# A change to a kernel

A Trainium2 kernel in Tile for eight cores. Each change is traced through the code before it is run; then its result is given, and at the end why.

## The inputs

From the reference program:

~~~python
kernel_name = 'mk_adaln_ffn_d1_seqx_r8_67c5cd'
~~~

The reference program's inputs, by name, type and shape, before any split over the cores:

~~~text
x: bfloat16 [64, 32, 512]
cond_512: bfloat16 [64, 64]
L0_cond_weights: bfloat16 [4, 32, 32, 3]
L0_cond_biases: bfloat16 [4, 32]
L0_cond_mod_w: bfloat16 [4, 32, 64]
L0_cond_mod_b: bfloat16 [4, 32]
L0_ffn_lora_A: bfloat16 [8, 16, 512]
L0_ffn_lora_B: bfloat16 [8, 512, 16]
L0_ffn_W: bfloat16 [512, 512]
L0_ffn_bias: bfloat16 [512]
L0_ffn_lora_weights: bfloat16 [8]
~~~

## The kernel

This version passes the check below.

~~~python
import numpy as np
import ml_dtypes
from concourse import mybir
from concourse.libnrt import (TRN2_NUM_CORES_PER_NODE, PhysicalAddress,
                              get_dma_mask_from_physical, logical_to_physical_core_id)
BF = mybir.dt.bfloat16
F32 = mybir.dt.float32
NODE = TRN2_NUM_CORES_PER_NODE
ALU = mybir.AluOpType
ACTF = mybir.ActivationFunctionType
EPS = 1e-8 * 288.0
BLUR = (0.125, 0.375, 0.375, 0.125)
def input_shard_spec():
    sh = ("core_a", "core_b", "hbm")
    return {"x": (sh, None, None), "cond_512": (sh, None)}
def bc(ap, axis, n):
    v = ap.unsqueeze(axis)
    shape = list(v.shape)
    shape[axis] = n
    return v.broadcast_to(shape)
def _consts():
    e32 = np.eye(32)
    ca = np.zeros((4, 32, 8, 32))
    for m in range(8):
        for k in range(3):
            if 0 <= m - k < 4:
                ca[k, :, m, :] = BLUR[m - k] * e32
    cu = np.zeros((4, 32, 2, 3, 32))
    for p in range(2):
        for i in range(3):
            for k in range(3):
                j = k - p - 1 + 2 * i
                if 0 <= j < 4:
                    cu[k, :, p, i, :] = 2 * BLUR[j] * e32
    sel = np.zeros((128, 3, 112))
    delta = np.zeros((128, 8))
    for s in range(8):
        for t in range(3):
            sel[t, 0, t * 8 + s] = 1
            sel[125 + t, 1, 40 + t * 8 + s] = 1
        sel[3:, 0, 96 + s] = 1
        sel[:125, 1, 96 + s] = 1
        sel[:, 2, 96 + s] = 1
    for r in range(112):
        delta[r, r % 8] = 1
    pat = np.zeros((128, 44))
    pat[:, 0:20] = 2.0
    pat[:, 0] = pat[:, 19] = 1.75
    pat[:, 22] = 2.0
    pat[:, 24:40] = 1.0
    pat[:, 42] = 1.0
    bfl = ml_dtypes.bfloat16
    early = np.concatenate([ca.reshape(128, 256), cu.reshape(128, 192), pat], 1).astype(bfl)
    late = np.concatenate([sel.reshape(128, 336), delta], 1).astype(bfl)
    return early, late
def kernel(tc, ins, outs):
    nc = tc.nc
    x, style, out = ins["x"], ins["cond_512"], outs[0]
    cw, cbias = ins["L0_cond_weights"], ins["L0_cond_biases"]
    mw, mb = ins["L0_cond_mod_w"], ins["L0_cond_mod_b"]
    lA, lB = ins["L0_ffn_lora_A"], ins["L0_ffn_lora_B"]
    W, fbias, lw = ins["L0_ffn_W"], ins["L0_ffn_bias"], ins["L0_ffn_lora_weights"]
    np_early, np_late = _consts()
    NE, NL = np_early.shape[1], np_late.shape[1]
    d_early = nc.inline_tensor(np_early, name="k_early")
    d_late = nc.inline_tensor(np_late, name="k_late")
    outr = out.rearrange("(b s) c l -> (s c) b l", s=4)
    V, SC, G, PE, SP = nc.vector, nc.scalar, nc.gpsimd, nc.tensor, nc.sync
    with tc.sbuf_pool(name="sb", bufs=1) as sb, tc.psum_pool(name="ps", bufs=1) as pp:
        ps = [pp.tile([128, 512], F32, name=f"ps{i}") for i in range(8)]
        def T(name, shape, dt=BF):
            return sb.tile(shape, dt, name=name)
        def flat(ap):
            return ap.rearrange("p a s -> p (a s)")
        wl = T("wl", [128, 32, 3])
        mwn = T("mwn", [128, 64])
        styn = T("styn", [8, 64])
        mwT = T("mwT", [65, 4, 4, 32])
        styT = T("styT", [65, 8])
        early = T("early", [128, NE])
        late = T("late", [128, NL])
        xed = T("xed", [32, 8, 14])
        xst = T("xst", [96, 8, 518])
        wn = T("wn", [128, 4, 512])
        an = T("an", [128, 512])
        bn = T("bn", [128, 8, 4, 16])
        lwc = T("lwc", [128, 1])
        bcol = T("bcol", [32, 4])
        xn = T("xn", [128, 2, 512])
        mine = T("mine", [128, 2, 512])
        identt = T("identt", [128, 128])
        onesq = T("onesq", [128, 128])
        ident = identt[:]
        i32 = identt[0:32, 0:32]
        ca = early[0:96, 0:256]
        cu = early[0:96, 256:448].rearrange("p (q i m) -> p q i m", q=2, i=3)
        pat1, pat2 = early[0:32, 448:471], early[0:32, 472:492]
        epsc = T("epsc", [128, 2], F32)
        r2 = T("r2", [128, 8, 32])
        r0 = T("r0", [128, 7, 32])
        r1 = T("r1", [128, 10, 32])
        xe = T("xe", [32, 16, 8])
        y0 = T("y0", [32, 16, 8])
        zt = T("zt", [32, 24, 8])
        wq = T("wq", [32, 2, 16, 8])
        lmask = T("lmask", [128, 2, 2], F32)
        wt = T("wt", [96, 128])
        wtsq = T("wtsq", [96, 4, 4, 32])
        s32 = T("s32", [128, 4, 8], F32)
        s2 = T("s2", [128, 4, 8])
        sq = T("sq", [128, 4, 8], F32)
        d2 = T("d2", [128, 8], F32)
        g3 = T("g3", [128, 8], F32)
        g2 = T("g2", [128, 8], F32)
        g1 = T("g1", [128, 8], F32)
        sq10 = T("sq10", [128, 8], F32)
        E = T("E", [96, 2, 3, 4, 32])
        As = T("As", [128, 2, 2, 4, 32])
        Ap = T("Ap", [128, 2, 2, 4, 32])
        Bp = T("Bp", [128, 2, 2, 4, 32])
        Dp = T("Dp", [128, 2, 2, 4, 32])
        fw = T("fw", [32, 384])
        fu = T("fu", [32, 192])
        bf32 = T("bf32", [32, 4], F32)
        bq = T("bq", [32, 5, 8])
        sb1 = T("sb1", [32, 8], F32)
        be1 = T("be1", [32, 23, 8], F32)
        bq2 = T("bq2", [32, 20, 8])
        b3p = T("b3p", [32, 12, 8])
        tmp2 = T("tmp2", [32, 23, 8], F32)
        S = T("S", [112, 8, 32])
        SF = T("SF", [112, 512])
        lw2 = T("lw2", [128, 1], F32)
        FT = T("FT", [128, 4, 512])
        bo = T("bo", [128, 4, 128])
        bT = T("bT", [128, 512])
        q3c = T("q3c", [128, 2], F32)
        d3c = T("d3c", [128, 2], F32)
        yT = T("yT", [128, 2, 4, 128])
        wz = T("wz", [128, 128])
        pw, pq = ps[0], ps[1]
        ch = [ps[2], ps[3]]
        xr = x.rearrange("s c l -> c s l")
        Wr = W.rearrange("(b o) l -> o b l", o=128)
        def rr(t, b, n=4):
            return flat(t[:, b:b + n, :])
        def sc4(g, h, m):
            return bc(bc(g[:, 4 * h:4 * h + 4], 1, m), 3, 32)
        def msv(P, m):
            return P.rearrange("p (m s o) -> p m s o", m=m, s=4)
        def warm(n):
            for _ in range(n):
                PE.matmul(out=ps[7][:, 0:128], lhsT=wz[:], rhs=wz[:], start=True, stop=True)
        def ld_xst(h):
            for j in range(3):
                SP.dma_start(out=xst[32 * j:32 * j + 32, 4 * h:4 * h + 4, 4 - j:516 - j], in_=xr[:, 4 * h:4 * h + 4, :])
        def loads():
            V.memset(xst[:, :, 0:4], 0.0)
            V.memset(xst[:, :, 514:518], 0.0)
            SP.dma_start(out=mwn[:], in_=mw.rearrange("l c d -> (l c) d"))
            SP.dma_start(out=flat(wl[:]), in_=cw.rearrange("l o c k -> (l o) (c k)"))
            SP.dma_start(out=styn[:], in_=style[:, :])
            SP.dma_start(out=mwT[64:65], in_=bc(mb[:, :].unsqueeze(0), 2, 4))
            SP.dma_start(out=early[:], in_=d_early[:, :])
            SP.dma_start(out=bcol[:], in_=cbias.rearrange("l c -> c l"), allow_slow_non_contiguous=True)
            SP.dma_start(out=wn[:, :, 0:256], in_=Wr[:, :, 0:256])
            SP.dma_start(out=bn[:].rearrange("p n q r -> p n (q r)"), in_=lB.rearrange("n (p q) r -> p n (q r)", q=4))
            SP.dma_start(out=lwc[:], in_=bc(lw[:], 1, 16), allow_slow_non_contiguous=True)
            SP.dma_start(out=wn[:, :, 256:512], in_=Wr[:, :, 256:512])
            SP.dma_start(out=an[:], in_=lA.rearrange("n r l -> (n r) l"))
            ld_xst(0)
            SP.dma_start(out=late[:], in_=d_late[:, :])
            SP.dma_start(out=SF[104:112, :], in_=fbias[:].partition_broadcast(8))
            ld_xst(1)
            SP.dma_start(out=xn[:], in_=x.rearrange("(b s) c l -> (s c) b l", s=4))
        def early_consts():
            V.memset(wz[:], 0.0)
            V.memset(onesq[:], 1.0)
            V.memset(epsc[:], EPS)
            V.memset(styT[:], 1.0)
            SC.activation(epsc[:, 1:2], epsc[:, 0:1], ACTF.Sqrt)
            G.affine_select(out=identt[:], in_=onesq[:], pattern=[[-1, 128]], compare_op=ALU.is_equal, fill=0.0,
                            base=0, channel_multiplier=1)
            V.memset(r2[:], 0.0)
            V.memset(r0[:], 0.0)
            V.memset(r1[:], 0.0)
            G.dma_start(out=xed[:, :, 0:7], in_=xr[:, :, 0:7], allow_slow_non_contiguous=True)
            G.dma_start(out=xed[:, :, 7:14], in_=xr[:, :, 505:512], allow_slow_non_contiguous=True)
            V.memset(xe[:], 0.0)
            V.memset(y0[:], 0.0)
            V.memset(zt[:], 0.0)
            V.memset(wq[:], 0.0)
            V.memset(lmask[:], 1.0)
            V.memset(lmask[0:3, 0, 0:1], 0.0)
            V.memset(lmask[:, 1, 1:2], 0.0)
            V.memset(lmask[0:125, 1, 1:2], 1.0)
        def style_a():
            for i, P, eng in ((0, ps[1], V.tensor_copy), (1, ps[3], SC.copy)):
                PE.matmul(out=P[0:64, 0:64], lhsT=mwn[:], rhs=ident[:, 64 * i:64 * i + 64], start=True, stop=True)
                eng(mwT[0:64, 2 * i:2 * i + 2], bc(P[0:64, 0:64].rearrange("p (l c) -> p l c", l=2), 2, 4))
        def style_b():
            PE.matmul(out=ps[2][0:64, 0:8], lhsT=styn[:], rhs=ident[0:8, 0:8], start=True, stop=True)
            V.tensor_copy(styT[0:64, :], ps[2][0:64, 0:8])
        def wtrans():
            for k in range(3):
                PE.matmul(out=pw[32 * k:32 * k + 32, 0:128], lhsT=wl[:, :, k], rhs=ident, start=True, stop=True)
            V.tensor_copy(wt[:], pw[0:96, 0:128])
            SC.activation(wtsq[:], bc(wt[:].rearrange("p (l c) -> p l c", l=4), 2, 4), ACTF.Square)
        def r2copy():
            for a in range(4):
                V.tensor_copy(r2[32 * a:32 * a + 32, a:a + 3, :], wl[64:96].rearrange("p c k -> p k c"))
        def r0copy():
            for a in range(4):
                G.tensor_copy(r0[32 * a:32 * a + 32, a + 1:a + 4, :], wl[0:32].rearrange("p c k -> p k c"))
        def style_s():
            for l in range(4):
                PE.matmul(out=ps[6][:, 160 + 8 * l:168 + 8 * l], lhsT=mwT[:, l].rearrange("p r c -> p (r c)"), rhs=styT[:],
                          start=True, stop=True)
            SC.activation(flat(s2[:]), ps[6][:, 160:192], ACTF.Square)
            SC.copy(flat(s32[:]), ps[6][:, 160:192])
        def demod():
            for l in range(4):
                PE.matmul(out=pq[:, 192 + 8 * l:200 + 8 * l], lhsT=wtsq[:, l].rearrange("p r c -> p (r c)"),
                          rhs=s2[0:96, l, :], start=True, stop=True)
            SC.activation(flat(sq[:]), pq[:, 192:224], ACTF.Sqrt, bias=epsc[:, 0:1])
            V.reciprocal(d2[:], sq[:, 2])
        def g21():
            G.tensor_tensor(g3[:], s32[:, 3], d2[:], ALU.mult)
            G.tensor_tensor(g2[:], s32[:, 2], s32[:, 1], ALU.mult)
            G.tensor_tensor(sq10[:], sq[:, 1], sq[:, 0], ALU.mult)
        def amat():
            for m in range(2):
                PE.matmul(out=pw[:, 128 + 32 * m:160 + 32 * m], lhsT=ca[:, 128 * m:128 * m + 128],
                          rhs=wt[:, 96:128], start=True, stop=True)
        def r1mat():
            pr = ps[5]
            for a in range(4):
                p, o = ((1, 0), (0, 1), (1, 1), (0, 2))[a]
                for i in range(3):
                    c = 32 * (i + o)
                    PE.matmul(out=pr[32 * a:32 * a + 32, c:c + 32], lhsT=cu[:, p, i, :], rhs=wt[:, 32:64], start=True, stop=True)
            for a in range(4):
                o = (0, 1, 1, 2)[a]
                SC.copy(r1[32 * a:32 * a + 32, 2 + o:5 + o, :], pr[32 * a:32 * a + 32, 32 * o:32 * o + 96].rearrange("p (b o) -> p b o", b=3))
        def fwmat():
            pf = ps[4]
            for m in range(6):
                PE.matmul(out=pf[0:32, 32 * m:32 * m + 32], lhsT=ca[:, 32 * m:32 * m + 32], rhs=wt[:, 96:128],
                          start=True, stop=True)
            for k in range(3):
                PE.matmul(out=pf[0:32, 192 + 64 * k:256 + 64 * k], lhsT=wl[:, :, k],
                          rhs=ident.rearrange("p (l z) -> p l z", l=2)[:, :, 0:32], start=True, stop=True)
            SC.copy(fw[:], pf[0:32, 0:384])
        def w02(l, k):
            c = 192 + 64 * k + 32 * (l == 2)
            return fw[:, c:c + 32]
        U = {(1, 0): 0, (1, 1): 32, (0, 0): 64, (1, 2): 96, (0, 1): 128, (0, 2): 160}
        def uf(p, i):
            return fu[:, U[p, i]:U[p, i] + 32]
        def fumat():
            pf, c = ps[5], 320
            for b in range(4):
                lo, hi = (32 if b == 3 else 0), (32 if b == 0 else 64)
                PE.matmul(out=pf[0:32, c:c + hi - lo], lhsT=r1[:, b + 2, :], rhs=ident[:, lo:hi], start=True, stop=True)
                c += hi - lo
            SC.copy(fu[:], pf[0:32, 320:512])
        pa = pw[:, 128:192].rearrange("p (m o) -> p m o", m=2)
        def asmul(h):
            V.tensor_tensor(As[:, h], bc(pa, 2, 4), sc4(s32[:, 3], h, 2), ALU.mult)
        def apmul(h):
            V.tensor_tensor(Ap[:, h], As[:, h], sc4(d2, h, 2), ALU.mult)
        def bmm(h):
            P, a0, a1 = ch[h], flat(Ap[:, h, 0]), flat(Ap[:, h, 1])
            PE.matmul(out=P[:, 0:128], lhsT=rr(r2, 0), rhs=a0, start=True, stop=True)
            PE.matmul(out=P[:, 128:256], lhsT=rr(r2, 4), rhs=a0, start=True, stop=False)
            PE.matmul(out=P[:, 128:256], lhsT=rr(r2, 0), rhs=a1, start=False, stop=True)
        def bmul(h):
            V.tensor_tensor(Bp[:, h], msv(ch[h][:, 0:256], 2), sc4(g2, h, 2), ALU.mult)
        def dmm(h):
            P, b0, b1 = ch[h], flat(Bp[:, h, 0]), flat(Bp[:, h, 1])
            PE.matmul(out=P[:, 0:128], lhsT=rr(r1, 2), rhs=b0, start=True, stop=False)
            PE.matmul(out=P[:, 0:128], lhsT=rr(r1, 0), rhs=b1, start=False, stop=True)
            PE.matmul(out=P[:, 128:256], lhsT=rr(r1, 6), rhs=b0, start=True, stop=False)
            PE.matmul(out=P[:, 128:256], lhsT=rr(r1, 4), rhs=b1, start=False, stop=True)
        def dmul(h):
            V.tensor_tensor(Dp[:, h], msv(ch[h][:, 0:256], 2), sc4(g1, h, 2), ALU.mult)
        def emm(h):
            P, d0, d1 = ch[h], flat(Dp[:, h, 0]), flat(Dp[:, h, 1])
            PE.matmul(out=P[0:96, 0:128], lhsT=rr(r0, 1, 3), rhs=d0, start=True, stop=True)
            PE.matmul(out=P[0:96, 128:256], lhsT=rr(r0, 4, 3), rhs=d0, start=True, stop=False)
            PE.matmul(out=P[0:96, 128:256], lhsT=rr(r0, 0, 3), rhs=d1, start=False, stop=True)
            PE.matmul(out=P[0:96, 256:384], lhsT=rr(r0, 3, 3), rhs=d1, start=True, stop=True)
        def emul(h):
            V.tensor_tensor(E[:, h], msv(ch[h][0:96, 0:384], 3), sc4(s32[0:96, 0], h, 3), ALU.mult)
        pe, psS = ps[5], ps[5]
        def xemul():
            G.tensor_tensor(xe[:, 1:15], xed[:].rearrange("p s q -> p q s"), bc(s32[0:32, 0], 1, 14), ALU.mult)
        def bias_a():
            G.tensor_copy(bf32[:], bcol[:])
        def bias_b():
            G.tensor_tensor(bq[:, 0:4], sq[0:32], bc(bf32[:], 2, 8), ALU.mult)
            G.tensor_copy(bq[:, 4], sq[0:32, 3])
            G.tensor_tensor(y0[:, 15, :], bq[:, 0], g1[0:32], ALU.mult)
            G.tensor_tensor(sb1[:], s32[0:32, 2], bc(bf32[:, 1], 1, 8), ALU.mult)
        def bias_c():
            G.tensor_tensor(be1[:], bc(sb1[:], 1, 23), bc(pat1, 2, 8), ALU.mult)
            G.tensor_tensor(bq2[:], bc(bq[:, 2], 1, 20), bc(pat2, 2, 8), ALU.mult)
            G.tensor_copy(b3p[:], bc(bq[:, 3], 1, 12))
        def d3col():
            for q in range(4):
                G.tensor_copy(q3c[32 * q:32 * q + 32], sq[32 * q:32 * q + 32, 3].rearrange("p (h s) -> p h s", h=2)[:, :, q])
        def edge0():
            o = pe[0:32, 0:96]
            PE.matmul(out=o, lhsT=i32, rhs=bc(bq[:, 0], 1, 12), start=True, stop=False)
            for k in range(3):
                PE.matmul(out=o.rearrange("p (w u s) -> p w u s", w=2, s=8), lhsT=w02(0, k),
                          rhs=xe[:].rearrange("p (w u) s -> p w u s", w=2)[:, :, k:k + 6, :], start=False, stop=(k == 2))
        def edge0m():
            V.tensor_tensor(y0[:, 1:13], pe[0:32, 0:96].rearrange("p (u s) -> p u s", s=8), bc(g1[0:32], 1, 12), ALU.mult)
        pz = pe[0:32, 128:128 + 184].rearrange("p (z s) -> p z s", s=8)
        def edge1():
            pz5 = pe[0:32, 128:128 + 160].rearrange("p (w u q s) -> p w u q s", w=2, u=5, q=2)
            for p in range(2):
                for i in range(3):
                    rhs = y0[:, 0:14].rearrange("p (w u) s -> p w u s", w=2)[:, :, i:i + 5, :]
                    PE.matmul(out=pz5[:, :, :, p, :], lhsT=uf(p, i), rhs=rhs, start=(i == 0), stop=(i == 2))
            for i in range(3):
                PE.matmul(out=pz[:, 20:23], lhsT=uf(0, i), rhs=y0[:, 13:16], start=(i == 0), stop=(i == 2))
        def edge1m():
            V.tensor_tensor(tmp2[:], pz, bc(g2[0:32], 1, 23), ALU.mult)
            V.tensor_tensor(zt[:, 1:24], tmp2[:], be1[:], ALU.add)
        def edge2():
            o = pe[0:32, 320:480]
            PE.matmul(out=o, lhsT=i32, rhs=flat(bq2[:]), start=True, stop=False)
            for k in range(3):
                rhs = zt[:].rearrange("p (w u) s -> p w u s", w=2)[:, :, k:k + 8, :]
                PE.matmul(out=o[:, 0:128].rearrange("p (w u s) -> p w u s", w=2, s=8), lhsT=w02(2, k), rhs=rhs, start=False, stop=False)
            for k in range(3):
                PE.matmul(out=o[:, 144:152], lhsT=w02(2, k), rhs=zt[:, 23], start=False, stop=(k == 2))
        def edge2m():
            V.tensor_tensor(wq[:, :, 1:11].rearrange("p q h s -> p h q s"),
                            pe[0:32, 320:480].rearrange("p (h q s) -> p h q s", q=2, s=8),
                            bc(bc(g3[0:32], 1, 2), 1, 10), ALU.mult)
        def edge3():
            PE.matmul(out=psS[0:96, 0:32], lhsT=flat(b3p[:]), rhs=i32, start=True, stop=False)
            for m in range(6):
                PE.matmul(out=psS[0:96, 0:32], lhsT=flat(wq[:, m % 2, m // 2:m // 2 + 12]), rhs=fw[:, 32 * m:32 * m + 32],
                          start=False, stop=(m == 5))
            PE.matmul(out=psS[96:112, 0:32], lhsT=flat(bq[:, 3:5]), rhs=i32, start=True, stop=False)
            for m in range(6):
                PE.matmul(out=psS[96:104, 0:32], lhsT=wq[:, 0, 10], rhs=fw[:, 32 * m:32 * m + 32], start=False, stop=(m == 5))
        def smul():
            V.tensor_tensor(S[:], bc(psS[0:112, 0:32], 1, 8), bc(late[0:112, 336:344], 2, 32), ALU.mult)
        def lora_a():
            G.tensor_scalar(lw2[:], lwc[:], 2.0, None, ALU.mult)
        def lora_b():
            SC.copy(bo[:].rearrange("p q (n r) -> p q n r", n=8), bn[:].rearrange("p n q r -> p q n r"))
        def lora_c():
            for q in range(4):
                PE.matmul(out=ps[1][:].rearrange("p (o q) -> p o q", q=4)[:, :, q], lhsT=bo[:, q], rhs=ident, start=True, stop=True)
            SC.activation(bT[:], ps[1][:], ACTF.Copy, scale=lw2[:, 0:1])
        FB = (6, 7, 4, 0)
        def ftr(lb):
            pf = ps[FB[lb]]
            for ob in range(4):
                PE.matmul(out=pf[:, 128 * ob:128 * ob + 128], lhsT=wn[:, ob, 128 * lb:128 * lb + 128], rhs=ident,
                          start=(ob == 0), stop=False, skip_group_check=True)
        def flora(lb):
            PE.matmul(out=ps[FB[lb]][:], lhsT=an[:, 128 * lb:128 * lb + 128], rhs=bT[:], start=False, stop=True, skip_group_check=True)
        def fevac(lb, eng=None):
            (eng or SC.copy)(FT[:, lb], ps[FB[lb]][:])
        def sfmat(lb):
            i = (0, 2, 2, 1)[lb]
            PE.matmul(out=ps[1][0:104, :], lhsT=late[:, 112 * i:112 * i + 104], rhs=FT[:, lb], start=(lb == 0), stop=(lb == 3))
        def sfevac():
            SC.copy(SF[0:104, :], ps[1][0:104, :])
        CB = ((6, 7), (2, 3))
        def conv(h, j):
            P = ps[CB[h][j]]
            for i in range(2):
                lb = 2 * j + i
                for s in range(4):
                    o = P[:, 128 * i + 32 * s:128 * i + 32 * s + 32]
                    for g in range(3):
                        PE.matmul(out=o, lhsT=xst[:, 4 * h + s, 128 * lb + 3 * g:128 * lb + 3 * g + 128],
                                  rhs=E[:, h, g, s, :], start=(i == 0 and s == 0 and g == 0), stop=(g == 2),
                                  skip_group_check=True)
        def yevac(h, j, eng):
            P = ps[CB[h][j]]
            if eng == "D":
                V.tensor_tensor(yT[:, h, 2 * j:2 * j + 2], P[:, 0:256].rearrange("p (b q) -> p b q", b=2),
                                bc(lmask[:, j], 2, 128), ALU.mult)
            else:
                for i in range(2):
                    SC.activation(yT[:, h, 2 * j + i], P[:, 128 * i:128 * i + 128], ACTF.Copy, scale=lmask[:, j, i:i + 1])
        PB = (4, 0)
        def ffn(h, j, last=False):
            PO = ps[PB[h]]
            for lb in (2 * j, 2 * j + 1):
                PE.matmul(out=PO[:], lhsT=yT[:, h, lb], rhs=FT[:, lb], start=(lb == 0), stop=(last and lb == 3))
        def ffn_s(h, last=False):
            PE.matmul(out=ps[PB[h]][:], lhsT=flat(S[:, 4 * h:4 * h + 4]), rhs=SF[:], start=False, stop=last)
        def final(h):
            V.scalar_tensor_tensor(mine[:, h], ps[PB[h]][:], d3c[:, h:h + 1], xn[:, h], ALU.mult, ALU.add)
        ET = mybir.EngineType
        with tc.manual_schedule(engines={ET.PE, ET.DVE, ET.Activation, ET.Pool, ET.SP}):
            loads()
            early_consts()
            warm(15)
            style_a()
            warm(3)
            wtrans()
            style_b()
            warm(3)
            style_s()
            r2copy()
            r0copy()
            bias_a()
            warm(6)
            amat()
            asmul(0)
            asmul(1)
            demod()
            warm(3)
            r1mat()
            xemul()
            g21()
            fwmat()
            ftr(0)
            apmul(0)
            V.reciprocal(g1[:], sq10[:])
            apmul(1)
            bmm(0)
            ftr(1)
            bias_b()
            lora_b()
            lora_a()
            bias_c()
            d3col()
            bmul(0)
            bmm(1)
            bmul(1)
            fumat()
            dmm(0)
            edge0()
            lora_c()
            dmul(0)
            edge0m()
            dmm(1)
            ftr(2)
            dmul(1)
            emm(0)
            ftr(3)
            flora(0)
            fevac(0)
            emul(0)
            emm(1)
            emul(1)
            flora(1)
            fevac(1)
            edge1()
            edge1m()
            conv(0, 0)
            flora(2)
            fevac(2)
            flora(3)
            fevac(3)
            conv(0, 1)
            yevac(0, 0, "D")
            edge2()
            edge2m()
            sfmat(0)
            sfmat(1)
            ffn(0, 0)
            edge3()
            yevac(0, 1, "D")
            smul()
            sfmat(2)
            sfmat(3)
            sfevac()
            V.reciprocal(d3c[:], q3c[:])
            ffn(0, 1)
            conv(1, 0)
            ffn_s(0, True)
            conv(1, 1)
            yevac(1, 0, "A")
            final(0)
            ffn(1, 0)
            yevac(1, 1, "A")
            ffn_s(1)
            ffn(1, 1, True)
            final(1)
        recvS = [T(f"recvS{b}", [128, 3, 512]) for b in range(2)]
        recvX = [T(f"recvX{b}", [128, 2, 4, 256]) for b in range(2)]
        allr = [r[:] for r in recvS + recvX]
        with tc.collective(replica_groups=[list(range(8))], shared_outs=allr, sems=6) as cc:
            for arm in tc.SwitchCoreId([mybir.EngineType.Pool], n=NODE):
                log = arm.logical
                rank = log % 8
                flag = arm.node_id_4 & 1
                root = PhysicalAddress.from_phys(logical_to_physical_core_id(log - rank, flag, trn_type="TRN2"))
                mask = get_dma_mask_from_physical(arm.pa.phys, root.phys)
                kw = dict(pid=root.pnc, routing_id=root.rid, dma_engine_mask=mask)
                if 0 < rank < 4:
                    for b in range(2):
                        cc.remote_dma(recvS[b][:, rank - 1], mine[:, b], remote_sem=cc.sems[b], **kw)
                elif rank >= 4:
                    for b in range(2):
                        for c in range(2):
                            cc.remote_dma(recvX[b][:, c, rank - 4], mine[:, b, 256 * c:256 * c + 256],
                                          remote_sem=cc.sems[2 + 2 * b + c], **kw)
                else:
                    cc.wait_entry_barrier(synchronizes=allr)
                    def total(lo, hi):
                        return sum(bin(get_dma_mask_from_physical(
                            logical_to_physical_core_id(log + r, flag, trn_type="TRN2"), root.phys)).count("1")
                            for r in range(lo, hi))
                    for b in range(2):
                        cc.wait_inc(cc.sems[b], total(1, 4), acquire=[recvS[b][:]])
                        for c in range(2):
                            cc.wait_inc(cc.sems[2 + 2 * b + c], total(4, 8), acquire=[recvX[b][:, c]])
        pid = SP.partition_id()
        with tc.If(pid == 0):
            def st_own(b):
                SP.dma_start(out=outr[:, b], in_=mine[:, b])
            def st_s(b):
                SP.dma_start(out=outr[:, b + 2:b + 8:2], in_=recvS[b][:])
            def st_x(b, c):
                SP.dma_start(out=outr[:, b + 8:16:2, 256 * c:256 * c + 256], in_=recvX[b][:, c])
            st_own(0)
            st_s(0)
            st_own(1)
            st_x(0, 0)
            st_s(1)
            st_x(0, 1)
            st_x(1, 0)
            st_x(1, 1)
~~~

## The check

Each version is built for the chip and then run in the instruction-level simulator with its race detector on. The run must end, and the outputs must be finite and agree with the reference within bounds. A version can fail by a data race, a semaphore race, a deadlock, NaN or inf, wrong values, a read of memory that it has not written, or a refusal by the build. The simulator fills memory that was never written with NaN and refuses most reads of bytes that still belong to an earlier tile. Tile gives a tile its slot at its first write; tiles of one tag take their slots in the order in which the code first writes them, while other ready work may be reordered; a deadlock over slots is found when the kernel is built.

## Change 1, to the kernel above

~~~diff
--- before.py
+++ after.py
@@ -115,7 +115,7 @@
         g1 = T("g1", [128, 8], F32)
         sq10 = T("sq10", [128, 8], F32)
         E = T("E", [96, 2, 3, 4, 32])
-        As = T("As", [128, 2, 2, 4, 32])
+        As = T("As", [128, 2, 4, 32])
         Ap = T("Ap", [128, 2, 2, 4, 32])
         Bp = T("Bp", [128, 2, 2, 4, 32])
         Dp = T("Dp", [128, 2, 2, 4, 32])
@@ -158,16 +158,14 @@
             V.memset(xst[:, :, 0:4], 0.0)
             V.memset(xst[:, :, 514:518], 0.0)
             SP.dma_start(out=mwn[:], in_=mw.rearrange("l c d -> (l c) d"))
+            SP.dma_start(out=styn[:], in_=style[:, :])
             SP.dma_start(out=flat(wl[:]), in_=cw.rearrange("l o c k -> (l o) (c k)"))
-            SP.dma_start(out=styn[:], in_=style[:, :])
             SP.dma_start(out=mwT[64:65], in_=bc(mb[:, :].unsqueeze(0), 2, 4))
             SP.dma_start(out=early[:], in_=d_early[:, :])
-            SP.dma_start(out=bcol[:], in_=cbias.rearrange("l c -> c l"), allow_slow_non_contiguous=True)
+            SP.dma_start(out=bn[:].rearrange("p n q r -> p n (q r)"), in_=lB.rearrange("n (p q) r -> p n (q r)", q=4))
             SP.dma_start(out=wn[:, :, 0:256], in_=Wr[:, :, 0:256])
-            SP.dma_start(out=bn[:].rearrange("p n q r -> p n (q r)"), in_=lB.rearrange("n (p q) r -> p n (q r)", q=4))
             SP.dma_start(out=lwc[:], in_=bc(lw[:], 1, 16), allow_slow_non_contiguous=True)
             SP.dma_start(out=wn[:, :, 256:512], in_=Wr[:, :, 256:512])
-            SP.dma_start(out=an[:], in_=lA.rearrange("n r l -> (n r) l"))
             ld_xst(0)
             SP.dma_start(out=late[:], in_=d_late[:, :])
             SP.dma_start(out=SF[104:112, :], in_=fbias[:].partition_broadcast(8))
@@ -184,8 +182,10 @@
             V.memset(r2[:], 0.0)
             V.memset(r0[:], 0.0)
             V.memset(r1[:], 0.0)
+            G.dma_start(out=an[:], in_=lA.rearrange("n r l -> (n r) l"))
             G.dma_start(out=xed[:, :, 0:7], in_=xr[:, :, 0:7], allow_slow_non_contiguous=True)
             G.dma_start(out=xed[:, :, 7:14], in_=xr[:, :, 505:512], allow_slow_non_contiguous=True)
+            G.dma_start(out=bcol[:], in_=cbias.rearrange("l c -> c l"), allow_slow_non_contiguous=True)
             V.memset(xe[:], 0.0)
             V.memset(y0[:], 0.0)
             V.memset(zt[:], 0.0)
@@ -205,10 +205,11 @@
             for k in range(3):
                 PE.matmul(out=pw[32 * k:32 * k + 32, 0:128], lhsT=wl[:, :, k], rhs=ident, start=True, stop=True)
             V.tensor_copy(wt[:], pw[0:96, 0:128])
-            SC.activation(wtsq[:], bc(wt[:].rearrange("p (l c) -> p l c", l=4), 2, 4), ACTF.Square)
+            wv = bc(wt[:].rearrange("p (l c) -> p l c", l=4), 2, 4)
+            V.tensor_tensor(wtsq[:], wv, wv, ALU.mult)
         def r2copy():
             for a in range(4):
-                V.tensor_copy(r2[32 * a:32 * a + 32, a:a + 3, :], wl[64:96].rearrange("p c k -> p k c"))
+                SC.copy(r2[32 * a:32 * a + 32, a:a + 3, :], wl[64:96].rearrange("p c k -> p k c"))
         def r0copy():
             for a in range(4):
                 G.tensor_copy(r0[32 * a:32 * a + 32, a + 1:a + 4, :], wl[0:32].rearrange("p c k -> p k c"))
@@ -216,8 +217,8 @@
             for l in range(4):
                 PE.matmul(out=ps[6][:, 160 + 8 * l:168 + 8 * l], lhsT=mwT[:, l].rearrange("p r c -> p (r c)"), rhs=styT[:],
                           start=True, stop=True)
+            SC.copy(flat(s32[:]), ps[6][:, 160:192])
             SC.activation(flat(s2[:]), ps[6][:, 160:192], ACTF.Square)
-            SC.copy(flat(s32[:]), ps[6][:, 160:192])
         def demod():
             for l in range(4):
                 PE.matmul(out=pq[:, 192 + 8 * l:200 + 8 * l], lhsT=wtsq[:, l].rearrange("p r c -> p (r c)"),
@@ -225,7 +226,6 @@
             SC.activation(flat(sq[:]), pq[:, 192:224], ACTF.Sqrt, bias=epsc[:, 0:1])
             V.reciprocal(d2[:], sq[:, 2])
         def g21():
-            G.tensor_tensor(g3[:], s32[:, 3], d2[:], ALU.mult)
             G.tensor_tensor(g2[:], s32[:, 2], s32[:, 1], ALU.mult)
             G.tensor_tensor(sq10[:], sq[:, 1], sq[:, 0], ALU.mult)
         def amat():
@@ -266,9 +266,13 @@
             SC.copy(fu[:], pf[0:32, 320:512])
         pa = pw[:, 128:192].rearrange("p (m o) -> p m o", m=2)
         def asmul(h):
-            V.tensor_tensor(As[:, h], bc(pa, 2, 4), sc4(s32[:, 3], h, 2), ALU.mult)
+            V.tensor_tensor(As[:], bc(pa, 2, 4), sc4(s32[:, 3], h, 2), ALU.mult)
         def apmul(h):
-            V.tensor_tensor(Ap[:, h], As[:, h], sc4(d2, h, 2), ALU.mult)
+            if h == 0:
+                V.tensor_tensor(Ap[:, 0], As[:], sc4(d2, 0, 2), ALU.mult)
+                V.tensor_tensor(g3[:], s32[:, 3], d2[:], ALU.mult)
+            else:
+                V.tensor_tensor(Ap[:, h], bc(pa, 2, 4), sc4(g3, h, 2), ALU.mult)
         def bmm(h):
             P, a0, a1 = ch[h], flat(Ap[:, h, 0]), flat(Ap[:, h, 1])
             PE.matmul(out=P[:, 0:128], lhsT=rr(r2, 0), rhs=a0, start=True, stop=True)
@@ -354,7 +358,7 @@
         def lora_a():
             G.tensor_scalar(lw2[:], lwc[:], 2.0, None, ALU.mult)
         def lora_b():
-            SC.copy(bo[:].rearrange("p q (n r) -> p q n r", n=8), bn[:].rearrange("p n q r -> p q n r"))
+            V.tensor_copy(bo[:].rearrange("p q (n r) -> p q n r", n=8), bn[:].rearrange("p n q r -> p q n r"))
         def lora_c():
             for q in range(4):
                 PE.matmul(out=ps[1][:].rearrange("p (o q) -> p o q", q=4)[:, :, q], lhsT=bo[:, q], rhs=ident, start=True, stop=True)
@@ -408,72 +412,72 @@
             early_consts()
             warm(15)
             style_a()
+            warm(1)
+            style_b()
             warm(3)
             wtrans()
-            style_b()
-            warm(3)
+            warm(2)
             style_s()
             r2copy()
             r0copy()
-            bias_a()
+            g21()
             warm(6)
             amat()
             asmul(0)
-            asmul(1)
             demod()
-            warm(3)
+            warm(2)
             r1mat()
+            bias_a()
             xemul()
-            g21()
             fwmat()
-            ftr(0)
             apmul(0)
-            V.reciprocal(g1[:], sq10[:])
             apmul(1)
             bmm(0)
-            ftr(1)
-            bias_b()
             lora_b()
             lora_a()
+            bias_b()
             bias_c()
             d3col()
+            fumat()
             bmul(0)
+            V.reciprocal(g1[:], sq10[:])
             bmm(1)
+            lora_c()
             bmul(1)
-            fumat()
             dmm(0)
+            ftr(0)
             edge0()
-            lora_c()
             dmul(0)
             edge0m()
             dmm(1)
-            ftr(2)
             dmul(1)
-            emm(0)
-            ftr(3)
+            ftr(1)
             flora(0)
             fevac(0)
+            emm(0)
             emul(0)
+            flora(1)
+            fevac(1)
+            ftr(2)
             emm(1)
             emul(1)
-            flora(1)
-            fevac(1)
+            ftr(3)
+            flora(2)
+            fevac(2)
             edge1()
             edge1m()
-            conv(0, 0)
-            flora(2)
-            fevac(2)
             flora(3)
             fevac(3)
+            conv(0, 0)
+            edge2()
             conv(0, 1)
+            edge2m()
             yevac(0, 0, "D")
-            edge2()
-            edge2m()
             sfmat(0)
             sfmat(1)
-            ffn(0, 0)
             edge3()
             yevac(0, 1, "D")
+            ffn(0, 0)
             smul()
             sfmat(2)
             sfmat(3)
~~~

### Trace

1. The hunks in order, with what each touches.
   - `As` shrinks from `[128, 2, 2, 4, 32]` to `[128, 2, 4, 32]`, losing the half index.
   - Loads: `styn` goes ahead of `wl`, `bn` goes ahead of the first half of `wn`, and `an` and `bcol` leave the SP queue for the Pool queue.
   - `wtsq` is made by `V.tensor_tensor(wtsq[:], wv, wv, ALU.mult)` instead of a ScalarE Square.
   - `r2copy` goes to ScalarE.
   - `style_s` copies `s32` before squaring into `s2`.
   - `g21` loses the `g3` line and keeps `g2` and `sq10`.
   - `asmul` writes the whole `As`. `apmul` forms `g3` on VectorE, and half 1 reads PSUM `pa` and `g3`.
   - `lora_b` goes to VectorE.
   - The schedule list: `style_b`, `g21`, `bias_a`, `bias_b`, `V.reciprocal(g1...)`, `fumat`, `lora_c`, the `ftr`/`flora`/`fevac` calls, `edge2`, `edge2m` and `ffn(0, 0)` move, and `asmul(1)` is dropped.

2. `As`. The only writer left is `asmul(0)`, with shape (128, 2, 4, 32). Its operands are `bc(pa, 2, 4)`, which is (128, 2, 4, 32), and `sc4(s32[:, 3], 0, 2)`: `s32[:, 3]` is (128, 8), the slice 0:4 becomes (128, 2, 4, 32). The only reader is `apmul(0)`. No `As[:, h]` remains, so the shape change closes.

3. `apmul(1)` reads `pa`, which is ps[0] columns 128:192, later than before. Who overwrites ps[0] next? `FB[3]` is 0, so `ftr(3)` does, and it comes after `emul(1)`. `amat` wrote those columns before `asmul(0)`. `g3` is written on VectorE by `apmul(0)`, just before `apmul(1)`, from `s32[:, 3]` and `d2`. `d2` comes from `V.reciprocal(d2[:], sq[:, 2])` in `demod`, which is earlier in the list. `Ap[:, 1]` equals pa · s32 · d2 as before, up to rounding. One PSUM input and one SBUF input is legal for VectorE. Closed.

4. Loads. `an` is first read by `flora(0)`, `bcol` by `bias_a`, `bn` by `lora_b`, `styn` by `style_b`. Each DMA is traced before its reader, and GpSimd may issue plain DMAs to SBUF. `style_b` also needs `styT`, set by `V.memset(styT[:], 1.0)` in `early_consts`, and `ident`, both earlier. Closed.

5. Engine moves. `V.tensor_tensor(wtsq...)` has both inputs in SBUF starting at partition 0, so they share a quadrant. `SC.copy(r2[32 * a:...])` reads `wl[64:96]` and writes SBUF, which the Trainium skill lists among ScalarE's plain copies; `V.memset(r2[:], 0.0)` precedes it. `V.tensor_copy(bo...)` is SBUF to SBUF. These close.

6. `g21` has moved. The new list runs `style_s()`, `r2copy()`, `r0copy()`, `g21()`, `warm(6)`, `amat()`, `asmul(0)`, `demod()`. The body of `g21` still holds two lines:
   `G.tensor_tensor(g2[:], s32[:, 2], s32[:, 1], ALU.mult)` and
   `G.tensor_tensor(sq10[:], sq[:, 1], sq[:, 0], ALU.mult)`.
   For `g2`, `s32` is written by `SC.copy(flat(s32[:]), ps[6][:, 160:192])` in `style_s`, earlier. That operand closes.

7. For `sq10`: who has written `sq` by then? The only line that writes `sq` is in `demod`: `SC.activation(flat(sq[:]), pq[:, 192:224], ACTF.Sqrt, bias=epsc[:, 0:1])`. No memset covers it; the memsets in `early_consts` name wz, onesq, epsc, styT, r2, r0, r1, xe, y0, zt, wq and lmask. `demod()` now comes after `g21()`; in the old list `g21()` followed `demod()`, with `r1mat` and `xemul` between.

8. Could dependency tracking put `demod`'s write first anyway? The dependencies come from the access history in the order of the code. At the `sq10` line there is no earlier write of `sq`, so there is no read-after-write edge to wait on; the later activation, being a write after a read, would be ordered behind the Pool read instead. The section is also under `tc.manual_schedule` naming Pool and Activation. So the read takes `sq[:, 0]` and `sq[:, 1]` before anything has written them. `sq` has bufs=1 and its own name, so no earlier tile's data legitimately stands there either.

9. The consequence downstream: `V.reciprocal(g1[:], sq10[:])` gives `g1`, which scales `Dp` in `dmul` and hence `E` and the output. NaN would spread, but the unwritten read is met first.

10. `g1` has a second order to check. The old list had `V.reciprocal(g1[:], sq10[:])` between `apmul(0)` and `apmul(1)`, before `bias_b()`. The new list has `bias_b()`, `bias_c()`, `d3col()`, `fumat()`, `bmul(0)` and only then the reciprocal. `bias_b` contains `G.tensor_tensor(y0[:, 15, :], bq[:, 0], g1[0:32], ALU.mult)`. The reciprocal is the only writer of `g1`. So this too reads a tile before its first write, independently of `sq10`. `bias_b`'s other inputs, `sq`, `s32` and `bf32` (from `bias_a`), are written earlier.

11. PSUM moves, briefly.
   - ps[5]: `fumat` uses 320:512, `edge0` 0:96, `edge1` 128:312, `edge2` 320:480 after `fu` has been copied out. Each open group in that bank is finished before the next begins in code order.
   - ps[1]: `lora_c` overwrites `pq` after the Sqrt activation has read 192:224, and `bT` is read out before `sfmat(0)`.
   - ps[6], ps[7], ps[4]: `ftr(0)` follows the readers of `style_s`; `conv(0, 0)` and `conv(0, 1)` follow `fevac(0)` and `fevac(1)`; `ffn(0, 0)` follows `fevac(2)` on ps[4].
   - `lora_c` still comes before `flora(0)`, and `edge2m` before `edge3`. Nothing further is found.

12. Weighing. Two reads lie ahead of their only writers on every schedule: `sq` in `g21` and `g1` in `bias_b`. The first in code order is `sq[:, 1]` and `sq[:, 0]` in the `sq10` line. A tile with no slot yet, or a slot full of NaN filling, leads to the same kind: a read of memory never written. NaN on the way, or the build stopping on a tile without a slot, are the alternatives in how it is reported. The forecast is a failure by an unwritten read.

Verdict before the run: it reads memory that it has not written, or goes out of bounds (chance of passing: 2 in 100).

### Result

The version read memory that it had not written, or went out of bounds.

~~~text
concourse.bass_interp.WorkerFailure: Worker process crashed during simulation: 1 (exit code 1), 2 (exit code 1), 5 (exit code 1), 7 (exit code 1), 8 (exit code 1)
Worker 1 raised RuntimeError: Attempt to read data for sbuf tensor sq_139 (id: 37) accessed memory that's uninitialized
(The other workers' errors are in this exception's `raised`, and on stderr.)
~~~

## Trying a fix

Step 7 found it: `sq` in the message is the operand of the `sq10` line in `g21()`, listed before `demod()`, its only writer. Step 10's `g1` in `bias_b()` is the same slip. Each writer must precede its reader; `g2` can stay early, since it needs only `s32`.

~~~diff
--- before.py
+++ after.py
@@ -226,7 +226,7 @@
             SC.activation(flat(sq[:]), pq[:, 192:224], ACTF.Sqrt, bias=epsc[:, 0:1])
             V.reciprocal(d2[:], sq[:, 2])
+            G.tensor_tensor(sq10[:], sq[:, 1], sq[:, 0], ALU.mult)
         def g21():
             G.tensor_tensor(g2[:], s32[:, 2], s32[:, 1], ALU.mult)
-            G.tensor_tensor(sq10[:], sq[:, 1], sq[:, 0], ALU.mult)
         def amat():
             for m in range(2):
@@ -436,4 +436,5 @@
             lora_b()
             lora_a()
+            V.reciprocal(g1[:], sq10[:])
             bias_b()
             bias_c()
@@ -441,5 +442,4 @@
             fumat()
             bmul(0)
-            V.reciprocal(g1[:], sq10[:])
             bmm(1)
             lora_c()
~~~

The Sqrt activation now precedes the `sq10` product, and the reciprocal precedes every reader of `g1`: `bias_b`, `edge0m` and `dmul`. VectorE waits for Pool's `sq10`, which needs nothing later from VectorE, so no cycle arises. No tile grows. The remaining risk is a fault hidden among the moved PSUM groups or loads; a walk of ps[0], ps[1] and ps[4] to ps[7] finds each bank read out before reuse, so a pass is likely. Chance of passing: 92 in 100.

The patched version passed the check.

The pass confirms that `sq` and `g1` are now written before their readers; the simulator alone shows this, since the patched version was not run on a chip. The patch cures both faults, though the move of the `sq10` line and the move of the reciprocal were not tested apart. It gives up the reciprocal's place behind `bmul(0)` on VectorE. Moving the `y0[:, 15, :]` line out of `bias_b()`, to between the reciprocal and `edge1()`, would have kept that place.

## Why change 1 failed

The rule is the check's: memory must be written before it is read, and in Tile a read takes a read-after-write dependency only from writes that stand earlier in the code. Before the change, `g21()` stood after `demod()` and the reciprocal before `bias_b()`, so the call order itself protected both operands.

A chip (not run) would be harmed: `sq10` would be computed from leftover bytes, and it feeds `g1`, which scales `Dp` and `y0`.

The trace in hindsight. Steps 6 to 8 decided it, and they hold; step 12 put that read first, as the run did. Step 10's second fault, `g1` read in `bias_b` before the reciprocal, is real in the code. The failing run stopped before it could give a message for `g1`, and the patched version mends both at once, so no run shows that one alone. The pass agrees with the closings of steps 2 to 5 and 11 in the simulator.

To carry over. When a call in a hand-ordered schedule is moved earlier, check every line in its body, not just the one it was moved for, against the first writer of each operand; when a producer such as the `g1` reciprocal is moved later, check every reader it passes.
